# Extra warm-up matmuls on the tensor engine around each round boundary of the recurrence, with semaphore waits in front of them

A Trainium2 kernel in raw Bass, reviewed for correctness before it was run.

## The reference

~~~python
import numpy as np
import jax
import jax.numpy as jnp
def _softmax(x, axis=-1):
    return jax.nn.softmax(x, axis=axis)
def _gelu(x):
    return jax.nn.gelu(x, approximate=True)
def _silu(x):
    return jax.nn.silu(x)
def _sigmoid(x):
    return jax.nn.sigmoid(x)
def _layernorm(x, axis=-1, eps=1e-05):
    m = jnp.mean(x, axis=axis, keepdims=True)
    v = jnp.var(x, axis=axis, keepdims=True)
    return (x - m) / jnp.sqrt(v + eps)
def _scatter_add(tgt, idx, src, axis=0):
    return tgt.at[idx].add(src)
def _segment_sum(src, seg, n):
    return jax.ops.segment_sum(src, seg, n)
kernel_name = 'mk_recurrent_d1_jaxref_r8_ce7b84'
def setup_inputs(seed: int=0):
    np.random.seed(seed)
    _w = jnp.asarray
    def _L0_attn_setup():
        import jax, jax.numpy as jnp
        import numpy as np
        from jax.scipy.linalg import expm
        EPS = 1e-05
        def _layernorm(x, g, b):
            m = x.mean(-1, keepdims=True)
            v = ((x - m) ** 2).mean(-1, keepdims=True)
            return (x - m) / jnp.sqrt(v + EPS) * g + b
        H, S, K = (128, 64, 3)
        B, T = (4, 512)
        key = jax.random.key(seed)
        ks = jax.random.split(key, 12)
        sc = 0.02
        inp = {'x': jax.random.normal(ks[0], (B, T, H), jnp.float32), 'A': -jnp.abs(jax.random.normal(ks[1], (S, S), jnp.float32) * sc), 'dt_A': jnp.asarray(0.1, jnp.float32), 'B_w': jax.random.normal(ks[2], (S, H), jnp.float32) * sc, 'B_b': jnp.zeros((S,), jnp.float32), 'C_w': jax.random.normal(ks[3], (S, H), jnp.float32) * sc, 'C_b': jnp.zeros((S,), jnp.float32), 'D_w': jax.random.normal(ks[4], (H, S), jnp.float32) * sc, 'D_b': jnp.zeros((H,), jnp.float32), 'conv_w': jax.random.normal(ks[5], (H, 1, K), jnp.float32) * sc, 'conv_b': jnp.zeros((H,), jnp.float32), 'gate_w': jax.random.normal(ks[6], (2 * H, H), jnp.float32) * sc, 'gate_b': jnp.zeros((2 * H,), jnp.float32), 'ln_in_g': jnp.ones((H,), jnp.float32), 'ln_in_b': jnp.zeros((H,), jnp.float32), 'ln_st_g': jnp.ones((S,), jnp.float32), 'ln_st_b': jnp.zeros((S,), jnp.float32)}
        return inp
    _L0_attn_in = _L0_attn_setup()
    def _L0_ffn_setup():
        import jax, jax.numpy as jnp
        import numpy as np
        from jax.scipy.linalg import expm
        B, S, D, E, K, NROT = (2, 256, 128, 8, 2, 3)
        EPS = 1e-05
        def _gelu(x):
            return jax.nn.gelu(x, approximate=False)
        def _forward(x, ln_gamma, ln_beta, abel_w, abel_b, moe_gate_w, moe_gate_b, ew1, eb1, ew2, eb2, gens, gc_w, gc_b):
            residual = x
            mu = jnp.mean(x, axis=-1, keepdims=True)
            var = jnp.mean((x - mu) ** 2, axis=-1, keepdims=True)
            xn = (x - mu) * jax.lax.rsqrt(var + EPS) * ln_gamma + ln_beta
            abel_out = _gelu(xn @ abel_w + abel_b)
            logits = xn @ moe_gate_w + moe_gate_b
            topw, topi = jax.lax.top_k(logits, K)
            topw = jax.nn.softmax(topw, axis=-1)
            w_dense = jnp.sum(jax.nn.one_hot(topi, E, dtype=xn.dtype) * topw[..., None], axis=-2)
            h = _gelu(jnp.einsum('bsd,edh->ebsh', xn, ew1) + eb1[:, None, None, :])
            eo = jnp.einsum('ebsh,ehd->ebsd', h, ew2) + eb2[:, None, None, :]
            moe_out = jnp.einsum('ebsd,bse->bsd', eo, w_dense)
            for i in range(NROT):
                moe_out = moe_out @ expm(gens[i])
            combined = jnp.concatenate([abel_out, moe_out], axis=-1)
            gate = jax.nn.sigmoid(combined @ gc_w + gc_b)
            mixed = abel_out * (1.0 - gate) + moe_out * gate
            return residual + mixed
        key = jax.random.key(seed)
        ks = jax.random.split(key, 16)
        sc = 0.02
        x = jax.random.normal(ks[0], (B, S, D), jnp.float32)
        ln_gamma = 1.0 + sc * jax.random.normal(ks[1], (D,), jnp.float32)
        ln_beta = sc * jax.random.normal(ks[2], (D,), jnp.float32)
        abel_w = sc * jax.random.normal(ks[3], (D, D), jnp.float32)
        abel_b = sc * jax.random.normal(ks[4], (D,), jnp.float32)
        moe_gate_w = sc * jax.random.normal(ks[5], (D, E), jnp.float32)
        moe_gate_b = sc * jax.random.normal(ks[6], (E,), jnp.float32)
        ew1 = sc * jax.random.normal(ks[7], (E, D, 2 * D), jnp.float32)
        eb1 = sc * jax.random.normal(ks[8], (E, 2 * D), jnp.float32)
        ew2 = sc * jax.random.normal(ks[9], (E, 2 * D, D), jnp.float32)
        eb2 = sc * jax.random.normal(ks[10], (E, D), jnp.float32)
        g = sc * jax.random.normal(ks[11], (NROT, D, D), jnp.float32)
        gens = 0.5 * (g - jnp.swapaxes(g, -1, -2))
        gc_w = sc * jax.random.normal(ks[12], (2 * D, 1), jnp.float32)
        gc_b = sc * jax.random.normal(ks[13], (1,), jnp.float32)
        return dict(x=x, ln_gamma=ln_gamma, ln_beta=ln_beta, abel_w=abel_w, abel_b=abel_b, moe_gate_w=moe_gate_w, moe_gate_b=moe_gate_b, ew1=ew1, eb1=eb1, ew2=ew2, eb2=eb2, gens=gens, gc_w=gc_w, gc_b=gc_b)
    _L0_ffn_in = _L0_ffn_setup()
    _d = {'L0_attn_x': _L0_attn_in['x'], 'L0_attn_A': _L0_attn_in['A'], 'L0_attn_dt_A': _L0_attn_in['dt_A'], 'L0_attn_B_w': _L0_attn_in['B_w'], 'L0_attn_B_b': _L0_attn_in['B_b'], 'L0_attn_C_w': _L0_attn_in['C_w'], 'L0_attn_C_b': _L0_attn_in['C_b'], 'L0_attn_D_w': _L0_attn_in['D_w'], 'L0_attn_D_b': _L0_attn_in['D_b'], 'L0_attn_conv_w': _L0_attn_in['conv_w'], 'L0_attn_conv_b': _L0_attn_in['conv_b'], 'L0_attn_gate_w': _L0_attn_in['gate_w'], 'L0_attn_gate_b': _L0_attn_in['gate_b'], 'L0_attn_ln_in_g': _L0_attn_in['ln_in_g'], 'L0_attn_ln_in_b': _L0_attn_in['ln_in_b'], 'L0_attn_ln_st_g': _L0_attn_in['ln_st_g'], 'L0_attn_ln_st_b': _L0_attn_in['ln_st_b'], 'L0_ffn_ln_gamma': _L0_ffn_in['ln_gamma'], 'L0_ffn_ln_beta': _L0_ffn_in['ln_beta'], 'L0_ffn_abel_w': _L0_ffn_in['abel_w'], 'L0_ffn_abel_b': _L0_ffn_in['abel_b'], 'L0_ffn_moe_gate_w': _L0_ffn_in['moe_gate_w'], 'L0_ffn_moe_gate_b': _L0_ffn_in['moe_gate_b'], 'L0_ffn_ew1': _L0_ffn_in['ew1'], 'L0_ffn_eb1': _L0_ffn_in['eb1'], 'L0_ffn_ew2': _L0_ffn_in['ew2'], 'L0_ffn_eb2': _L0_ffn_in['eb2'], 'L0_ffn_gens': _L0_ffn_in['gens'], 'L0_ffn_gc_w': _L0_ffn_in['gc_w'], 'L0_ffn_gc_b': _L0_ffn_in['gc_b']}
    _x0 = _d['L0_attn_x']
    _d['L0_attn_x'] = jax.random.normal(jax.random.fold_in(jax.random.key(seed), 1), (8, 512, 128), dtype=_x0.dtype)
    del _x0
    return _d
def reference(L0_attn_x, L0_attn_A, L0_attn_dt_A, L0_attn_B_w, L0_attn_B_b, L0_attn_C_w, L0_attn_C_b, L0_attn_D_w, L0_attn_D_b, L0_attn_conv_w, L0_attn_conv_b, L0_attn_gate_w, L0_attn_gate_b, L0_attn_ln_in_g, L0_attn_ln_in_b, L0_attn_ln_st_g, L0_attn_ln_st_b, L0_ffn_ln_gamma, L0_ffn_ln_beta, L0_ffn_abel_w, L0_ffn_abel_b, L0_ffn_moe_gate_w, L0_ffn_moe_gate_b, L0_ffn_ew1, L0_ffn_eb1, L0_ffn_ew2, L0_ffn_eb2, L0_ffn_gens, L0_ffn_gc_w, L0_ffn_gc_b):
    def _L0_attn_ref(x, A, dt_A, B_w, B_b, C_w, C_b, D_w, D_b, conv_w, conv_b, gate_w, gate_b, ln_in_g, ln_in_b, ln_st_g, ln_st_b):
        import jax, jax.numpy as jnp
        import numpy as np
        from jax.scipy.linalg import expm
        EPS = 1e-05
        def _layernorm(x, g, b):
            m = x.mean(-1, keepdims=True)
            v = ((x - m) ** 2).mean(-1, keepdims=True)
            return (x - m) / jnp.sqrt(v + EPS) * g + b
        Bt, T, H = x.shape
        K = conv_w.shape[-1]
        pad = K // 2
        x_norm = _layernorm(x, ln_in_g, ln_in_b)
        xc = jnp.transpose(x_norm, (0, 2, 1))
        xc = jax.lax.conv_general_dilated(xc, conv_w, window_strides=(1,), padding=[(pad, pad)], dimension_numbers=('NCH', 'OIH', 'NCH'), feature_group_count=H)
        xc = xc + conv_b[None, :, None]
        x_norm = x_norm + jnp.transpose(xc, (0, 2, 1))
        gate_all = x_norm @ gate_w.T + gate_b
        gate, input_gate = (gate_all[..., :H], gate_all[..., H:])
        gate = jax.nn.sigmoid(gate)
        Bm = x_norm * jax.nn.sigmoid(input_gate) @ B_w.T + B_b
        Cm = x_norm @ C_w.T + C_b
        A_bar = expm(dt_A * A)
        def step(state, bc):
            b_t, c_t = bc
            s = state @ A_bar + b_t
            s = _layernorm(s, ln_st_g, ln_st_b)
            return (s, c_t * s)
        state0 = jnp.zeros((Bt, A.shape[0]), x.dtype)
        _, ys = jax.lax.scan(step, state0, (jnp.transpose(Bm, (1, 0, 2)), jnp.transpose(Cm, (1, 0, 2))))
        ssm = jnp.transpose(ys, (1, 0, 2))
        ssm = ssm @ D_w.T + D_b
        return ssm * gate
    def _L0_ffn_ref(x, ln_gamma, ln_beta, abel_w, abel_b, moe_gate_w, moe_gate_b, ew1, eb1, ew2, eb2, gens, gc_w, gc_b):
        import jax, jax.numpy as jnp
        import numpy as np
        from jax.scipy.linalg import expm
        B, S, D, E, K, NROT = (2, 256, 128, 8, 2, 3)
        EPS = 1e-05
        def _gelu(x):
            return jax.nn.gelu(x, approximate=False)
        def _forward(x, ln_gamma, ln_beta, abel_w, abel_b, moe_gate_w, moe_gate_b, ew1, eb1, ew2, eb2, gens, gc_w, gc_b):
            residual = x
            mu = jnp.mean(x, axis=-1, keepdims=True)
            var = jnp.mean((x - mu) ** 2, axis=-1, keepdims=True)
            xn = (x - mu) * jax.lax.rsqrt(var + EPS) * ln_gamma + ln_beta
            abel_out = _gelu(xn @ abel_w + abel_b)
            logits = xn @ moe_gate_w + moe_gate_b
            topw, topi = jax.lax.top_k(logits, K)
            topw = jax.nn.softmax(topw, axis=-1)
            w_dense = jnp.sum(jax.nn.one_hot(topi, E, dtype=xn.dtype) * topw[..., None], axis=-2)
            h = _gelu(jnp.einsum('bsd,edh->ebsh', xn, ew1) + eb1[:, None, None, :])
            eo = jnp.einsum('ebsh,ehd->ebsd', h, ew2) + eb2[:, None, None, :]
            moe_out = jnp.einsum('ebsd,bse->bsd', eo, w_dense)
            for i in range(NROT):
                moe_out = moe_out @ expm(gens[i])
            combined = jnp.concatenate([abel_out, moe_out], axis=-1)
            gate = jax.nn.sigmoid(combined @ gc_w + gc_b)
            mixed = abel_out * (1.0 - gate) + moe_out * gate
            return residual + mixed
        return _forward(x, ln_gamma, ln_beta, abel_w, abel_b, moe_gate_w, moe_gate_b, ew1, eb1, ew2, eb2, gens, gc_w, gc_b)
    x = L0_attn_x
    xn = _layernorm(x, axis=-1)
    s = _L0_attn_ref(xn, L0_attn_A, L0_attn_dt_A, L0_attn_B_w, L0_attn_B_b, L0_attn_C_w, L0_attn_C_b, L0_attn_D_w, L0_attn_D_b, L0_attn_conv_w, L0_attn_conv_b, L0_attn_gate_w, L0_attn_gate_b, L0_attn_ln_in_g, L0_attn_ln_in_b, L0_attn_ln_st_g, L0_attn_ln_st_b)
    g = _silu(_L0_ffn_ref(xn, L0_ffn_ln_gamma, L0_ffn_ln_beta, L0_ffn_abel_w, L0_ffn_abel_b, L0_ffn_moe_gate_w, L0_ffn_moe_gate_b, L0_ffn_ew1, L0_ffn_eb1, L0_ffn_ew2, L0_ffn_eb2, L0_ffn_gens, L0_ffn_gc_w, L0_ffn_gc_b))
    x = x + s * g
    return x
_drawn_inputs = setup_inputs
def setup_inputs(seed=0):
    import zlib
    import numpy as np
    out = dict(_drawn_inputs(seed))
    spreads = {'L0_attn_B_b': (0.0, 0.53),
     'L0_attn_C_b': (0.0, 0.676),
     'L0_attn_D_b': (0.0, 0.269),
     'L0_attn_conv_b': (0.0, 0.8),
     'L0_attn_gate_b': (0.0, 0.8),
     'L0_attn_ln_in_g': (1.0, 0.6),
     'L0_attn_ln_in_b': (0.0, 0.8),
     'L0_attn_ln_st_g': (1.0, 0.6),
     'L0_attn_ln_st_b': (0.0, 0.362)}
    factors = {'L0_attn_A': 8.0,
     'L0_attn_B_w': 8.0,
     'L0_attn_C_w': 3.028,
     'L0_attn_conv_w': 8.0,
     'L0_attn_gate_w': 8.0,
     'L0_ffn_ln_gamma': 8.0,
     'L0_ffn_ln_beta': 8.0,
     'L0_ffn_abel_w': 8.0,
     'L0_ffn_abel_b': 37.479,
     'L0_ffn_moe_gate_w': 8.0,
     'L0_ffn_moe_gate_b': 8.0,
     'L0_ffn_ew1': 8.0,
     'L0_ffn_eb1': 8.0,
     'L0_ffn_ew2': 8.0,
     'L0_ffn_eb2': 60.857,
     'L0_ffn_gens': 8.0,
     'L0_ffn_gc_w': 8.0}
    for name, (base, spread) in spreads.items():
        noise = np.random.default_rng([zlib.crc32(name.encode()), seed]).standard_normal(out[name].shape)
        drawn = base * np.exp(spread * noise) if base else spread * noise
        out[name] = jnp.asarray(drawn.astype(out[name].dtype))
    for name, factor in factors.items():
        out[name] = (out[name] * factor).astype(out[name].dtype)
    return out
~~~

## The kernel before

This version passed the check below.

Parts that the change does not touch are left out, as marked.

~~~python
from contextlib import ExitStack
import concourse.bass as bass
from concourse import mybir
ALU = mybir.AluOpType
ACT = mybir.ActivationFunctionType
AX_X = mybir.AxisListType.X
F32 = mybir.dt.float32
BF16 = mybir.dt.bfloat16
I32 = mybir.dt.int32
P = 128
EPS = 1e-5
SCALE_STEPS = 5
TAYLOR = 10
UNROLL = 8
ROWS = 128
HALVES = 2
SEG = 16
ROUNDS = 5
RECORDS = 5
OUT_PLACES = 5
FIRST_STEP = 12
MAGIC_ROUNDS = 2
TOLERANCE = 1e-5
ROOT_TOLERANCE = 4e-4
NEWTON_ROUNDS = 2
ds = bass.ds
ROOT_SCALE = 0.375 ** 0.5
ROOT_MAGIC = float(0x5F3759DF - 3051435)
ROOT_LINEAR = -1.25 / ROOT_SCALE
ROOT_CONST = 1.875
MAGIC_LINEAR = -1.2512444 / ROOT_SCALE
MAGIC_CONST = 1.87624543
def build(nc, I, out):
    NB, T, H = I["L0_attn_x"].shape
    S = I["L0_attn_A"].shape[0]
    E, _, F = I["L0_ffn_ew1"].shape
    NROT = I["L0_ffn_gens"].shape[0]
    K = F // P
    SUB = T // P
    NS = NB * SUB
    L = T // SEG
    W = P + 1
    RECORD = F + K * W + K + (W + 1) // 2
    Q = NS // HALVES
    HALF_TILES = Q * P * 2 // ROWS + E - 1
    HALF_ROWS = HALF_TILES * ROWS
    TILES = HALVES * HALF_TILES
    RW = P + 1
    JUNK = HALF_ROWS + 1
    CHUNK = 3
# ... lines 51 to 53 left out
    with ExitStack() as ctx:
        sems = {}
        def sem(name):
            if name not in sems:
                sems[name] = ctx.enter_context(nc.semaphore(name))
            return sems[name]
        def sb(name, shape, dt=F32):
            return ctx.enter_context(nc.sbuf_tensor(name, shape, dt))
        banks = [ctx.enter_context(nc.psum_tensor(f"bank{i}", [P, 512], F32)) for i in range(8)]
# ... lines 63 to 132 left out
        eb2_parts = nc.dram_tensor("eb2_parts", (E, 3, (W + 1) // 2), F32).ap()
# ... lines 134 to 140 left out
        X = sb("X", [P, NS, P])
# ... lines 142 to 149 left out
        CT = xaT[:, :, 0:2 * P].rearrange("p b (m n) -> p b m n", n=P)
# ... lines 151 to 162 left out
        XE, XT, EX, ET = (desk[:, i * 512:(i + 1) * 512].rearrange("p (m n) -> p m n", m=4) for i in range(4))
# ... lines 164 to 167 left out
        def buf(i):
            return fx[:, i * 512:(i + 1) * 512].rearrange("p (s h) -> p s h", s=SUB)
        values = [buf(0), buf(1), buf(6), buf(4)]
        silus = [buf(2), buf(3)]
        abel_now = buf(5)
# ... lines 173 to 176 left out
        sorted_rows = [nc.dram_tensor(f"sorted_rows{h}", (HALF_ROWS, RW), F32).ap() for h in range(HALVES)]
        token_rows = [nc.dram_tensor(f"token_rows{h}", (JUNK + 2 * Q * P, W), F32).ap() for h in range(HALVES)]
        N_W = 21
# ... lines 180 to 818 left out
        HALF = UNROLL // 2
        PER = L + 1
        PER0 = L - FIRST_STEP + 1
        BASE = PER0 + (ROUNDS - 1) * PER
# ... lines 823 to 828 left out
        def state(r, k):
            return Wst[:, k, :] if r == ROUNDS - 1 else ring[:, k % UNROLL, :]
        def cubic(dve, out, z, y, name, count, linear=ROOT_LINEAR, const=ROOT_CONST):
            dve.scalar_tensor_tensor(out=w_now, in0=z, scalar=linear, in1=z, op0=ALU.add, op1=ALU.mult).then_inc(sem("root_w"), 1)
# ... lines 833 to 841 left out
        def root(dve, r, k, prev):
# ... lines 843 to 849 left out
            else:
# ... lines 851 to 853 left out
                dve.wait_ge(sem("norm"), turn)
                if r < ROUNDS - NEWTON_ROUNDS:
                    cubic(dve, rho, z, rho, "root", turn)
                else:
                    dve.scalar_tensor_tensor(out=rho, in0=z, scalar=1.5, in1=rho, op0=ALU.add, op1=ALU.mult).then_inc(sem("root"), 1)
        def vector_step(dve, r, k, while_waiting):
# ... lines 860 to 864 left out
            if k == first:
                while_waiting()
                if r == ROUNDS - 1:
                    dve.wait_ge(sem(f"scattered{HALVES - 1}"), 16 * 2 * Q)
                dve.wait_ge(sem("product"), turn)
# ... lines 870 to 877 left out
        def vector_boundary(dve, r):
# ... lines 879 to 883 left out
            dve.tensor_scalar(ends[:, :], last, Rho[:, L:L + 1], None, ALU.mult).then_inc(sem("state_T"), 1)
            if MAGIC_ROUNDS - 1 <= r < ROUNDS - 1:
                unit = ROOT_SCALE if r + 1 < ROUNDS - NEWTON_ROUNDS else -0.5
                dve.scalar_tensor_tensor(out=guess_scale[:, 1:], in0=Rho[:, 1:], scalar=unit / S, in1=Rho[:, 1:], op0=ALU.mult, op1=ALU.mult)
                dve.scalar_tensor_tensor(out=guess_eps[:, 1:], in0=Rho[:, 1:], scalar=unit * EPS, in1=Rho[:, 1:], op0=ALU.mult, op1=ALU.mult)\
                   .then_inc(sem("guess"), 1)
            dve.wait_ge(sem("product"), turn)
            if r < 2:
# ... lines 892 to 894 left out
                dve.tensor_copy(start_now, psN).then_inc(sem("state"), 1)
            elif r < ROUNDS - 1:
                dve.wait_ge(sem("secant"), 7 * (r - 2) + 5)
                dve.tensor_tensor_reduce(sqk[:, :], secant_x, psN2, x_inverse, x_offset, ALU.mult, ALU.add, x_factor).then_inc(sem("secant"), 1)
# ... lines 899 to 904 left out
            else:
                dve.tensor_tensor(gaps[:, 0:S], psN, start_now, ALU.subtract).then_inc(sem("gap"), 1)
            if MAGIC_ROUNDS - 1 <= r < ROUNDS - 1:
                dve.wait_ge(sem("guess"), r - MAGIC_ROUNDS + 2)
        def secant_part(dve, r, k):
# ... lines 910 to 1037 left out
        gates = gi.rearrange("p b (s h) -> p b s h", s=SUB)
        abel = xT.rearrange("p b (s h) -> p b s h", s=SUB)
        outb = abel
        neg_half = sb("neg_half", [P, P])
        diagonals = experts[:, :, :].rearrange("p e r -> p (e r)")[:, 0:NB // HALVES * SUB * 2 * P]\
            .rearrange("p (n s j h) -> p n s j h", n=NB // HALVES, s=SUB, j=2)
        STEPS = (L - FIRST_STEP) + (ROUNDS - 1) * L
# ... lines 1045 to 1047 left out
        LAST = STEPS - L
        SLOTS = TILES + 3
        FIRST_SLOT = 20
        SLOT_AT = {}
# ... lines 1052 to 1055 left out
        LAST_SLOT = max(SLOT_AT)
        ABEL_AT = {0: 0, 4: 1, 8: 2, 12: 3, 16: 4, 25: 5, 43: 6, 61: 7}
        GATE_AT = {1: 0, 5: 1, 9: 2, 13: 3, 17: 4, 31: 5, 49: 6, 67: 7}
        ROWS_AT = {3: 0, 7: 1, 11: 2, 15: 3, 19: 4, 37: 5, 55: 6, 73: 7}
        C_AT = {79: 0, 85: 1, 91: 2, 97: 3, 103: 4, 109: 5, 115: 6, 121: 7}
        SCATTER_LEAD = 12
        SCATTERS_AT = {t: (2, 1, 2, 1, 2)[t % 5] for t in range(20)}
        SCATTERS_AT.update({t: 1 for t in range(20, 25)})
        SCATTERS_AT.update({t: 1 for t in range(25, 55) if t % 2 == 0})
        assert SCATTER_LEAD + sum(SCATTERS_AT.values()) == 4 * Q
        MIX_AT = [79, 86, 93, 100, 122, 127, 132, 137]
        VALUES_PER_STEP = 2
        SUMMED = NB // HALVES
# ... lines 1069 to 1084 left out
        def factor_part(dve, n, part):
# ... lines 1086 to 1093 left out
            elif part == 2:
                dve.wait_ge(sem("factor"), factors_before(n) + 2)
                dve.wait_ge(sem("abel_rows"), n + 1)
                dve.tensor_tensor(u, u, dot_h[:, mine], ALU.add).then_inc(sem("factor"), 1)
            elif n >= SUMMED:
# ... lines 1099 to 1105 left out
        def value_part(dve, n, i):
            _, _, _, a, rest_g = factors(n)
            v = values[n % 4]
            part, s = divmod(i, SUB)
            if i == 0:
# ... lines 1111 to 1119 left out
            else:
                t = dve.scalar_tensor_tensor(out=v[:, s, :], in0=abel[:, n, s, :], scalar=rest_g[:, s:s + 1], in1=v[:, s, :],
                                             op0=ALU.mult, op1=ALU.add)
                if s == SUB - 1:
                    t.then_inc(sem("ffn"), 1)
        def base_part(dve, n):
            dve.wait_ge(sem("mix_rows"), n + 1)
            dve.tensor_tensor(values[n % 4], values[n % 4], abel[:, n], ALU.add).then_inc(sem("base"), 1)
        def summed_part(dve, n, s):
            _, _, _, _, twice_g = factors(n)
            v = values[n % 4]
            if s == 0:
                dve.wait_ge(sem("factor"), factors_before(n) + 4)
# ... lines 1133 to 1138 left out
        def silu_part(dve, n):
            dve.wait_ge(sem("silu"), n + 1)
            v = values[n % 4]
            dve.scalar_tensor_tensor(out=v, in0=silus[n % 2], scalar=1.0, in1=v, op0=ALU.add, op1=ALU.mult).then_inc(sem("activated"), 1)
        def gate_part(dve, n):
# ... lines 1144 to 1147 left out
            dve.wait_ge(sem("activated"), n + 1)
            dve.scalar_tensor_tensor(out=gates[:, n], in0=gates[:, n], scalar=1.0, in1=values[n % 4], op0=ALU.add, op1=ALU.mult).then_inc(sem("mixed"), 1)
        def vector_mix(dve, n, t):
            at = t - MIX_AT[n]
# ... lines 1152 to 1172 left out
        def scalar_mix(act, n, t):
            _, u, th, _, _ = factors(n)
            v = values[n % 4]
            at = t - MIX_AT[n]
            def x_rows(first, end):
# ... lines 1178 to 1206 left out
                act.activation(silus[n % 2], v, ACT.Silu).then_inc(sem("silu"), 1)
            elif n < SUMMED and t == value_steps(n)[1]:
                act.wait_ge(sem("ffn"), n + 1)
                if n >= 2:
                    act.wait_ge(sem("activated"), n - 1)
                act.activation(silus[n % 2], v, ACT.Tanh, scale=0.5).then_inc(sem("silu"), 1)
        def state_rows(n):
            return Wst[:, n * SUB:(n + 1) * SUB, :]
        def normalise(eng, again, n):
            r = Rho[:, n * SUB + 1:(n + 1) * SUB + 1]
            eng.tensor_tensor(state_rows(n), state_rows(n), r.unsqueeze(2).broadcast_to([P, SUB, S]), ALU.mult).then_inc(sem("normalised"), 1)
        def normalise_rows(act, n):
            act.wait_ge(sem("root"), roots_before(ROUNDS - 1) + (n + 1) * SUB)
            for q in range(n * SUB, (n + 1) * SUB):
                t = act.activation(Wst[:, q, :], Wst[:, q, :], ACT.Identity, scale=Rho[:, q + 1:q + 2])
            t.then_inc(sem("normalised"), 1)
        def state_transposes(pe, again, n):
            pe.wait_ge(sem("normalised"), NB * again + n + 1)
            if again or n:
                pe.wait_ge(sem("state_affine"), NB * again + n)
            else:
                pe.wait_ge(sem("rows_T"), TILES)
            for i in range(2):
                q = 2 * n + i
                t = pe.transpose(bank_in[:, i * P:(i + 1) * P], Wst[:, 2 * q:2 * q + 2, :].rearrange("p k n -> p (k n)"), ident[:, :])
            t.then_inc(sem("cs_T"), 1)
        def state_affine(act, again, n):
            act.wait_ge(sem("cs_T"), NB * again + n + 1)
            act.activation(csT[:, 2 * n:2 * n + 2, :], bank_in[:, 0:2 * P].rearrange("p (k n) -> p k n", k=2), ACT.Identity,
                           scale=col["ln_st_g"], bias=col["ln_st_b"]).then_inc(sem("state_affine"), 1)
        def scaled_by_C(dve, again, n):
            dve.wait_ge(sem("state_affine"), NB * again + n + 1)
            cs = csT[:, 2 * n:2 * n + 2, :]
            dve.tensor_tensor(cs, cs, CT[:, n], ALU.mult).then_inc(sem("csT"), 1)
        def ssm_bank(n):
            return (bank_side, bank_pre)[n % 2]
        def ssm_product(pe, again, n):
            pe.wait_ge(sem("csT"), NB * again + n + 1)
            if again or n >= 2:
                pe.wait_ge(sem("gated_ssm"), NB * again + n - 1)
            else:
                pe.wait_ge(sem("CT_copied"), NB)
            o = ssm_bank(n)
            pe.matmul(o[:, :], ones3[:, :], D_b3, start=True, stop=False)
            for s in range(SUB):
                t = pe.matmul(o[:, s * P:(s + 1) * P], csT[:, 2 * n + s // 2, :], D_wT[:, s % 2, :], start=False, stop=(s == SUB - 1))
            t.then_inc(sem("ssm"), 1)
        def gated_ssm(dve, again, n):
            dve.wait_ge(sem("ssm"), NB * again + n + 1)
            if not again:
                dve.wait_ge(sem("mixed"), n + 1)
            dve.scalar_tensor_tensor(out=outb[:, n], in0=ssm_bank(n)[:, :].rearrange("p (s h) -> p s h", s=SUB), scalar=0.25 if n < SUMMED else 0.5,
                                     in1=gates[:, n], op0=ALU.mult, op1=ALU.mult).then_inc(sem("gated_ssm"), 1)
        def residual(pool, again, n):
            pool.wait_ge(sem("gated_ssm"), NB * again + n + 1)
            pool.tensor_tensor(outb[:, n], outb[:, n], X[:, n * SUB:(n + 1) * SUB, :], ALU.add).then_inc(sem("final_rows"), 1)
        def store(sp, again, n):
            sp.wait_ge(sem("final_rows"), NB * again + n + 1)
            sp.dma_start(out.rearrange("b (q k) h -> (b q) k h", k=L)[:, n * SUB:(n + 1) * SUB, :], outb[:, n]).then_inc(sem("out_stored"), 16)
        def vector_redo(dve):
            dve.wait_ge(sem("out_stored"), 16 * NB)
            for n in range(NB):
                normalise(dve, 1, n)
            for n in range(NB):
                scaled_by_C(dve, 1, n)
                gated_ssm(dve, 1, n)
        def tensor_redo(pe):
            for n in range(NB):
                state_transposes(pe, 1, n)
                if n:
                    ssm_product(pe, 1, n - 1)
            ssm_product(pe, 1, NB - 1)
        def scalar_redo(act):
            for n in range(NB):
                state_affine(act, 1, n)
        def pool_redo(pool):
            for n in range(NB):
                residual(pool, 1, n)
        def store_redo(sp):
            for n in range(NB):
                store(sp, 1, n)
            sp.wait_ge(sem("out_stored"), 16 * NB * 2)
        def summed_at(t):
            for n in range(SUMMED, NB):
                if 0 <= t - MIX_AT[n] < SUB:
                    return n, t - MIX_AT[n]
            return None
        def tail_at(t, first):
            n, off = divmod(t - LAST - first, SUB)
            return n if off == 0 and 0 <= n < NB else None
        with nc.Block() as block:
            @block.tensor
            def _(pe):
                def abel_pre(n):
                    if n:
                        pe.wait_ge(sem("abel_rows"), n)
                    pe.matmul(bank_pre[:, :], abel_in[:, :], xT[:, n, :], start=True, stop=True).then_inc(sem("abel_pre"), 1)
                def gate_pre(n):
                    if n:
                        pe.wait_ge(sem("abel_rows"), n)
                    pe.matmul(bank_side[:, :], ones3[:, :], gate_b3, start=True, stop=False)
                    for s in range(SUB):
                        t = pe.matmul(bank_side[:, s * P:(s + 1) * P], xaT[:, n, s * P:(s + 1) * P], gate_wT[:, 0, :], start=False, stop=(s == SUB - 1))
                    t.then_inc(sem("gate_pre"), 1)
                def abel_transposes(n):
                    pe.wait_ge(sem("abel"), n + 1)
                    pe.wait_ge(sem("gate"), n + 1)
                    for s in range(SUB):
                        o = bank_pre[:, s * W:(s + 1) * W] if s < SUB - 1 else bank_side[:, 0:W]
                        t = pe.matmul(o, abel_now[:, s, :], ident_gc[:, :], start=True, stop=True)
                    t.then_inc(sem("abel_T"), 1)
                def C_proj(n):
                    pe.wait_ge(sem("abel_rows"), NB)
                    if n:
                        pe.wait_ge(sem("CT_copied"), n)
                    pe.matmul(bank_side[:, :], C_wT[:, :, :].rearrange("p a n -> p (a n)"), xaT[:, n, :], start=True, stop=True).then_inc(sem("C_proj"), 1)
                def rows_transpose(g):
                    if g % CHUNK == 0:
                        c = g // CHUNK
                        pe.wait_ge(sem(f"rows_in{c % 3}"), 16 * (c // 3 + 1))
                    if g:
                        pe.wait_ge(sem("rows_T"), g)
                    pe.transpose(bank_in[:, 0:P], rows_in[:, g % (3 * CHUNK), 0:P], ident[:, :]).then_inc(sem("rows_seen"), 1)
                def layer1(g):
                    w, _, _, _ = record_of(g)
                    pe.wait_ge(sem(f"record{g % RECORDS}"), 16 * (g // RECORDS + 1))
                    pe.wait_ge(sem("rows_T"), g + 1)
                    for k in range(K):
                        t = pe.matmul(hidden_bank(g)[:, k * P:(k + 1) * P], w[:, k * P:(k + 1) * P], rows_T[:, g % 2, :], start=True, stop=True)
                    t.then_inc(sem("pre_hidden"), 1)
                def layer2(g):
                    _, w, _, bias = record_of(g)
                    pe.wait_ge(sem("hidden"), g + 1)
                    if g >= 2:
                        pe.wait_ge(sem("rows_copied_out"), g - 1)
                    o = out_bank(g)
                    for k in range(K):
                        pe.matmul(o, hidden[:, g % 2, k, :], w[k], start=(k == 0), stop=False)
                    pe.matmul(o, ones_all3[:, :], bias, start=False, stop=True).then_inc(sem("rows_done"), 1)
                def summed_rows(n, s):
                    if s == 0:
                        pe.wait_ge(sem(f"pulled{n % 4}"), 16 * (n // 4 + 1))
                    if (n, s) == (SUMMED, 0):
                        pe.wait_ge(sem("neg_half"), 1)
                        pe.wait_ge(sem("hidden"), TILES)
                        pe.wait_ge(sem("rows_copied_out"), TILES)
                    pe.wait_ge(sem("diagonal"), (n - SUMMED) * SUB + s + 1)
                    o = summed_bank(n)[:, s * P:(s + 1) * P]
                    pe.matmul(o, neg_half[:, :], abel[:, n, s, :], start=True, stop=False)
                    for j in range(2):
                        t = pe.matmul(o, diagonals[:, n - SUMMED, s, j, :], pulls[:, n % 4, s, j, 0:P], start=False, stop=(j == 1))
                    if s == SUB - 1:
                        t.then_inc(sem("summed"), 1)
                def keep_warm(times, bank):
                    for _ in range(times):
                        pe.matmul(banks[bank][:, :], ones_all3[:, :], bias_all3[:, 1].rearrange("p s h -> p (s h)"), start=True, stop=True)
                front_tensor(pe)
                pe.wait_ge(sem("eb2_copied"), 1)
                pe.wait_ge(sem("ew2r_ready"), E)
                pe.wait_ge(sem("bias3_ready"), 1)
                pe.wait_ge(sem("sort_tables"), 1)
                pe.wait_ge(sem("weights_loaded"), 16 * N_W)
                keep_warm(12, 2)
                for t in range(STEPS):
                    r, k, turn = round_of(t)
                    if r == ROUNDS - 2 and k == 0:
                        pe.wait_ge(sem("state_T"), turn)
                        pe.matmul(psK, shift[:, :], start_now, start=True, stop=True)
                    tensor_step(pe, turn)
                    if t < FIRST_SLOT and t not in ABEL_AT and t not in GATE_AT and t not in ROWS_AT:
                        keep_warm(2, 2)
                    elif t > LAST_SLOT and t not in C_AT and tail_at(t, 6) is None and tail_at(t, 9) is None and summed_at(t) is None:
                        if t >= MIX_AT[NB - 1]:
                            pe.wait_ge(sem("ffn"), SUMMED + 1)
                        keep_warm(4, 4 if MIX_AT[SUMMED] <= t < MIX_AT[NB - 1] else 1)
                    if t in SLOT_AT:
                        j = SLOT_AT[t]
                        if 2 <= j < TILES + 2:
                            layer1(j - 2)
                        if j < TILES:
                            rows_transpose(j)
                        if j >= 3:
                            layer2(j - 3)
                    if t in ABEL_AT:
                        abel_pre(ABEL_AT[t])
                    if t in GATE_AT:
                        gate_pre(GATE_AT[t])
                    if t in ROWS_AT:
                        abel_transposes(ROWS_AT[t])
                    if t in C_AT:
                        C_proj(C_AT[t])
                    if summed_at(t) is not None:
                        summed_rows(*summed_at(t))
                    n = tail_at(t, 6)
                    if n is not None:
                        state_transposes(pe, 0, n)
                    n = tail_at(t, 9)
                    if n is not None:
                        ssm_product(pe, 0, n)
                    if k == L - 1:
                        tensor_boundary(pe, turn + 1)
                state_transposes(pe, 0, NB - 1)
                ssm_product(pe, 0, NB - 2)
                pe.wait_ge(sem("close_col"), 1)
                pe.transpose(psF, close[:, 0:1], ident[:, :]).then_inc(sem("close_row"), 1)
                ssm_product(pe, 0, NB - 1)
                fallback(pe, tensor_round, tensor_redo)
            @block.scalar
            def _(act):
                def C_rows(n):
                    act.wait_ge(sem("C_proj"), n + 1)
                    for a in range(2):
                        half = slice(a * S, (a + 1) * S)
                        t = act.activation(CT[half, n, :, :], bank_side[half, :].rearrange("p (m a h) -> p m a h", m=2, a=2)[:, :, a, :],
                                           ACT.Identity, bias=C_b_col[half])
                    t.then_inc(sem("CT_copied"), 1)
                def abel_gelu(n):
                    act.wait_ge(sem("abel_pre"), n + 1)
                    if n:
                        act.wait_ge(sem("abel_T"), n)
                    act.activation(abel_now, bank_pre[:, :].rearrange("p (s h) -> p s h", s=SUB), ACT.Gelu, bias=abel_b_col).then_inc(sem("abel"), 1)
                def gate_tanh(n):
                    act.wait_ge(sem("gate_pre"), n + 1)
                    act.activation(gi[:, n, :], bank_side[:, :], ACT.Tanh, scale=0.5).then_inc(sem("gate"), 1)
                def abel_copies(n):
                    act.wait_ge(sem("abel_T"), n + 1)
                    three = bank_pre[:, 0:3 * W].rearrange("p (s w) -> p s w", w=W)
                    q = n * SUB
                    act.copy(abel[:, n, 0:3, :], three[:, :, 0:P])
                    act.copy(abel[:, n, 3, :], bank_side[:, 0:P])
                    act.activation(dot_h[:, q:q + 3], three[:, :, P], ACT.Identity, scale=0.5, bias=half_gc_b)
                    act.activation(dot_h[:, q + 3:q + 4], bank_side[:, P:W], ACT.Identity, scale=0.5, bias=half_gc_b).then_inc(sem("abel_rows"), 1)
                def rows_transposed(g):
                    act.wait_ge(sem("rows_seen"), g + 1)
                    if g >= 2:
                        act.wait_ge(sem("pre_hidden"), g - 1)
                    act.activation(rows_T[:, g % 2, :], bank_in[:, 0:P], ACT.Identity, scale=col["ln_gamma"], bias=col["ln_beta"]).then_inc(sem("rows_T"), 1)
                def gelus(g):
                    _, _, bias, _ = record_of(g)
                    act.wait_ge(sem("pre_hidden"), g + 1)
                    if g >= 2:
                        act.wait_ge(sem("rows_done"), g - 1)
                    for k in range(K):
                        t = act.activation(hidden[:, g % 2, k, :], hidden_bank(g)[:, k * P:(k + 1) * P], ACT.Gelu, bias=bias[:, k:k + 1])
                    t.then_inc(sem("hidden"), 1)
                def rows_copied(g):
                    act.wait_ge(sem("rows_done"), g + 1)
                    if g >= OUT_PLACES:
                        act.wait_ge(sem(f"rows_out{g % OUT_PLACES}"), 16 * (g // OUT_PLACES))
                    act.copy(rows_out[:, g % OUT_PLACES, :], out_bank(g)).then_inc(sem("rows_copied_out"), 1)
                front_scalar(act)
                act.wait_ge(sem("weights_ready"), 1)
                act.activation(neg_half[:, :], ident[:, :], ACT.Identity, scale=-0.5).then_inc(sem("neg_half"), 1)
                for t in range(STEPS + 12):
                    if t in SLOT_AT:
                        j = SLOT_AT[t]
                        if 2 <= j < TILES + 2:
                            gelus(j - 2)
                        if j < TILES:
                            rows_transposed(j)
                        if j >= 3:
                            rows_copied(j - 3)
                    if t in ABEL_AT:
                        abel_gelu(ABEL_AT[t])
                    if t in GATE_AT:
                        gate_tanh(GATE_AT[t])
                    if t in ROWS_AT:
                        abel_copies(ROWS_AT[t])
                    if t in C_AT:
                        C_rows(C_AT[t])
                    for n in range(NB):
                        scalar_mix(act, n, t)
                    n = tail_at(t, 5)
                    if n is not None and n < NB - 1:
                        normalise_rows(act, n)
                    n = tail_at(t, 6)
                    if n is not None:
                        state_affine(act, 0, n)
                fallback(act, None, scalar_redo)
            @block.vector
            def _(dve):
                def while_waiting(t):
                    for n in range(NB):
                        vector_mix(dve, n, t)
                    n = tail_at(t, 8)
                    if n is not None:
                        scaled_by_C(dve, 0, n)
                    n = tail_at(t, 11)
                    if n is not None:
                        gated_ssm(dve, 0, n)
                    n = tail_at(t, 12)
                    if n is not None:
                        residual(dve, 0, n)
                front_vector(dve)
                first_start(dve)
                for t in range(STEPS):
                    r, k, turn = round_of(t)
                    vector_step(dve, r, k, lambda: while_waiting(t))
                    secant_part(dve, r, k)
                    if k == L - 1:
                        vector_boundary(dve, r)
                normalise(dve, 0, NB - 1)
                scaled_by_C(dve, 0, NB - 2)
                vector_check(dve)
                scaled_by_C(dve, 0, NB - 1)
                for t in range(STEPS, STEPS + 12):
                    for n in range(NB):
                        vector_mix(dve, n, t)
                vector_verdict(dve)
                residual(dve, 0, NB - 3)
                gated_ssm(dve, 0, NB - 2)
                residual(dve, 0, NB - 2)
                gated_ssm(dve, 0, NB - 1)
                residual(dve, 0, NB - 1)
                fallback(dve, vector_round, vector_redo)
            @block.gpsimd
            def _(pool):
                def scatter(i):
                    h, i = divmod(i, 2 * Q)
                    q, j = h * Q + i // 2, i % 2
                    pool.indirect_dma_start(sorted_rows[h], bass.IndirectOffsetOnAxis(ap=slots[:, j, q:q + 1], axis=0), sort_rows[:, q, :], None)\
                        .then_inc(sem(f"scattered{h}"), 16)
                def row_numbers(c):
                    mine = slice(c * CHUNK, (c + 1) * CHUNK)
                    here = slice((c % 3) * CHUNK, (c % 3 + 1) * CHUNK)
                    pool.wait_ge(sem(f"rows_in{c % 3}"), 16 * (c // 3 + 1))
                    pool.tensor_tensor(token_rows_i[:, mine], row_numbers_in[:, here].squeeze(2), row_shift_i[:, mine], ALU.add)\
                        .then_inc(sem("token_rows"), 1)
                def rows_back(g):
                    h = g // HALF_TILES
                    pool.wait_ge(sem("token_rows"), g // CHUNK + 1)
                    pool.wait_ge(sem("rows_copied_out"), g + 1)
                    pool.indirect_dma_start(token_rows[h], bass.IndirectOffsetOnAxis(ap=token_rows_i[:, g:g + 1], axis=0), rows_out[:, g % OUT_PLACES, :], None)\
                        .then_inc(sem(f"rows_out{g % OUT_PLACES}"), 16)
                front_gpsimd(pool)
                pool.sem_inc(sem("stored"), 2)
                pool.wait_ge(sem("rows_cleared"), 16 * HALVES)
                pool.wait_ge(sem("slots_ready"), 1)
                for i in range(SCATTER_LEAD):
                    scatter(i)
                sent = SCATTER_LEAD
                for t in range(STEPS):
                    r, k, turn = round_of(t)
                    j = SLOT_AT.get(t - 1)
                    paced = sem("state_T") if r < MAGIC_ROUNDS else sem("product")
                    if j is not None and 3 <= j:
                        pool.wait_ge(paced, turn)
                        rows_back(j - 3)
                    for _ in range(SCATTERS_AT.get(t, 0)):
                        pool.wait_ge(paced, turn)
                        scatter(sent)
                        sent += 1
                    j = SLOT_AT.get(t)
                    if j is not None and j < TILES and j % CHUNK == 0:
                        if j == 0:
                            pool.wait_ge(sem("tiles_known"), 2)
                        row_numbers(j // CHUNK)
                fallback(pool, pool_round, pool_redo)
            @block.sync
            def _(sp):
                def fetch(g):
                    e = sp.value_load(expert_of[0:1, g:g + 1], min_val=0, max_val=E - 1)
                    if g >= RECORDS:
                        sp.wait_ge(sem("rows_done"), g - RECORDS + 1)
                    sp.dma_start(record[:, g % RECORDS], experts[:, ds(e, 1), :].squeeze(1)).then_inc(sem(f"record{g % RECORDS}"), 16)
                def load_rows(c):
                    h, t = divmod(c * CHUNK, HALF_TILES)
                    if t == 0:
                        sp.wait_ge(sem(f"scattered{h}"), 16 * 2 * Q)
                    if c >= 3:
                        sp.wait_ge(sem("rows_seen"), (c - 2) * CHUNK)
                        sp.wait_ge(sem("token_rows"), c - 2)
                    at = (c % 3) * CHUNK
                    sp.dma_start(rows_in[:, at:at + CHUNK, :], sorted_rows[h][t * ROWS:(t + CHUNK) * ROWS, :].rearrange("(c p) h -> p c h", p=P))\
                      .then_inc(sem(f"rows_in{c % 3}"), 16)
                def pull(n):
                    h, i = divmod(n, NB // HALVES)
                    if i == 0:
                        for p in range(OUT_PLACES):
                            done = len(range(p, (h + 1) * HALF_TILES, OUT_PLACES))
                            sp.wait_ge(sem(f"rows_out{p}"), 16 * done)
                    if n >= 4:
                        sp.wait_ge(sem("ffn"), n - 3)
                    first = JUNK + i * 2 * T
                    sp.dma_start(pulls[:, n % 4], token_rows[h][first:first + 2 * T, :].rearrange("(p s j) w -> p s j w", p=P, j=2)).then_inc(sem(f"pulled{n % 4}"), 16)
                front_sync(sp)
                sp.wait_ge(sem("ew1_loaded"), 16)
                sp.wait_ge(sem("ew2r_ready"), E)
                sp.wait_ge(sem("eb2_stored"), 32)
                sp.wait_ge(sem("slots_ready"), 1)
                sp.wait_ge(sem("tiles_known"), 2)
                for g in range(RECORDS):
                    fetch(g)
                for c in range(3):
                    load_rows(c)
                for g in range(TILES):
                    if g + RECORDS < TILES:
                        fetch(g + RECORDS)
                    if g % CHUNK == 0 and g // CHUNK + 3 < TILES // CHUNK:
                        load_rows(g // CHUNK + 3)
                    if g == HALF_TILES + 5:
                        for n in range(NB // HALVES):
# ... lines 1609 to 1615 left out
_INS = ["L0_attn_x", "L0_attn_A", "L0_attn_dt_A", "L0_attn_B_w", "L0_attn_B_b", "L0_attn_C_w", "L0_attn_C_b", "L0_attn_D_w",
# ... lines 1617 to 1620 left out
def kernel(**inputs):
# ... lines 1622 to 1627 left out
    for name in _INS:
# ... lines 1629 to 1632 left out
        I[name] = nc.dram_tensor(f"in_{name}", a.shape, _mybir.dt.from_np(a.dtype), kind="ExternalInput").ap()
    out = nc.dram_tensor("out_0", inputs["L0_attn_x"].shape, _mybir.dt.float32, kind="ExternalOutput").ap()
# ... lines 1635 to 1638 left out
~~~

## The change

The tensor engine goes idle at each round boundary while the vector engine prepares the next start states, so its clock can fall back. The change fills that gap with throwaway matmuls into bank 6: three before `tensor_boundary` and, in every round but the last, five after it. From round 1 on, the tensor engine first waits until the scalar engine has finished the abel work issued up to the current step. That way bank 6 can be overwritten safely.

~~~diff
--- before.py
+++ after.py
@@ -1403,9 +1403,16 @@
                     n = tail_at(t, 9)
                     if n is not None:
                         ssm_product(pe, 0, n)
                     if k == L - 1:
+                        if r:
+                            pe.wait_ge(sem("abel_rows"), sum(at <= t for at in ROWS_AT.values()))
+                            if r < 3:
+                                pe.wait_ge(sem("abel"), sum(at <= t for at in ABEL_AT.values()))
+                        keep_warm(3, 6)
                         tensor_boundary(pe, turn + 1)
+                        if r < ROUNDS - 1:
+                            keep_warm(5, 6)
                 state_transposes(pe, 0, NB - 1)
                 ssm_product(pe, 0, NB - 2)
                 pe.wait_ge(sem("close_col"), 1)
                 pe.transpose(psF, close[:, 0:1], ident[:, :]).then_inc(sem("close_row"), 1)
~~~

## The check

The check is the build for the chip, then a run in the instruction-level simulator with its race detector on. The run must end, and the outputs must be finite and agree with the reference within bounds. The ways it can end:

A. it passes
B. a data race: two accesses to the same memory (SBUF, PSUM or DRAM) that nothing orders, a PSUM bank conflict among them
C. a semaphore race: a wait that different increments can meet, or an increment or clear that is not ordered with a wait and can change what the wait sees
D. deadlock or hang: instructions wait on each other for ever, whether the build finds the cycle, the simulator stops, or the run times out
E. NaN or inf turns up in an output or on the way
F. wrong values: finite, but they differ from the reference by more than the check allows
G. a read of memory that was never written or still holds another tile's data, or an access out of bounds
H. the build refuses the kernel: no space, an operand or instruction that the hardware rules do not allow, or a check of the builder such as low-precision accumulation
I. the chip stops the program with an error

## The review, before the run

**Step numbers.** T = 512 and SEG = 16 give L = 32. With FIRST_STEP = 12 and ROUNDS = 5, STEPS = 20 + 4·32 = 148. The branch `k == L - 1` is taken at t = 19, 51, 83, 115 and 147, for r = 0 to 4.

**New waits against their increments (least trusted place).** The new line is `pe.wait_ge(sem("abel_rows"), sum(at <= t for at in ROWS_AT.values()))`.
- `ROWS_AT = {3: 0, 7: 1, ..., 73: 7}` maps step to batch. Its use, `if t in ROWS_AT: abel_transposes(ROWS_AT[t])`, confirms this.
- The steps are the keys. The values are the batch numbers 0 to 7.
- At t = 51 every value is at most 51, so the sum is 8. Counting keys would give 6: 3, 7, 11, 15, 19 and 37.

Can `abel_rows` reach 8 at t = 51?
- It is incremented once per `abel_copies(n)` on the scalar engine, behind `act.wait_ge(sem("abel_T"), n + 1)`.
- `abel_T` is incremented only by `abel_transposes` on the tensor engine.
- Batches 6 and 7 are issued there at t = 55 and t = 73, later in the same instruction stream. The semaphore can reach 6 at most.
- The tensor engine therefore waits on work that it would itself issue after the wait.

The next wait has the same error. `ABEL_AT.values()` also sums to 8 at t = 51, while only seven `abel_pre` calls have been issued (0, 4, 8, 12, 16, 25, 43). It could not be met either.

No other engine can release this. The vector engine needs `product` from the blocked `tensor_boundary`, and the scalar engine needs `abel_T`. GpSimd and sync are paced by `product`, `rows_seen` and `rows_done`. The run stops in round 1.

At r = 2, 3 and 4 the intended count really is 8, so the formula would be harmless there. At r = 0 the `if r:` skips it.

**Bank 6.** `keep_warm(…, 6)` writes all 512 columns. The bank map is not shown. Waits on exactly `abel` and `abel_rows` suggest that bank 6 is `bank_pre`. If so, two places are open.
- At t = 19, `abel_transposes(4)` writes `bank_pre`, and the unguarded `keep_warm(3, 6)` follows at once. `abel_copies(4)` reads it on the scalar engine with nothing between them. The Trainium skill's PSUM page says that two engines on one bank and quadrant collide. This would come before the hang at t = 51.
- At t = 147, `ssm_product(5)` (t = 145) has filled `bank_pre`. `gated_ssm(5)` runs on the vector engine in step 147, and the new code does not wait on `gated_ssm`.

The first is the main rival outcome: a detector that stops at the first conflicting access would report it before the hang. It depends on an unseen assignment, whereas the hang follows from visible lines under any bank map.

**Checked and safe.**
- `keep_warm` reads `ones_all3` and `bias_all3`, which are ready behind `bias3_ready`, waited for before the loop. The same operands were used before the change.
- Shape, dtype and start/stop flags match the existing `keep_warm` calls, and a full 512-column fp32 output fits one bank.
- The warm matmuls increment no semaphore, so no existing count shifts.
- Matmuls run in program order on the tensor engine, as the Trainium skill's TensorE page states. Later tensor-engine writes to bank 6 cannot be overtaken by the warm ones.
- Numerics are unchanged unless bank 6 holds live data.

**Chances.** A 2%, B 38%, C 1%, D 55%, E 1%, F 2%, G 0.5%, H 0.5%, I 0%.

Forecast: D

## The result

The version failed with a data race.

~~~text
PsumBankConflict: PSUM bank conflict (core 0): Activation READ(bank6) and the earlier PE WRITE(bank6) both use PSUM bank 6, partitions 0-31, and nothing orders them: the earlier instruction is PE instruction #483 and engine Activation is only synchronized with PE instructions through #480. Two engines may not access one 2048-byte PSUM bank within the same 32-partition quadrant at the same time, reads included and whether or not their bytes overlap (here partitions 0-127 on PE and 0-127 on Activation): the bank is one single-ported RAM per partition and the hardware does not arbitrate. On trn2 the NEFF runs to completion and NRT reports TRAINIUM_NC_ERROR_TYPE_PSUM_COLLISION (NRT_EXEC_COMPLETED_WITH_ERR, code 1004), a colliding read can return corrupted data and a colliding Activation or DVE write is mostly dropped; measured for every pairing of a PE write, an Activation read or write and a DVE read or write in one block, clean across quadrants and across banks. Order the two with a semaphore wait, or put them on different banks. (neuron-cc's scheduler fences such pairs, in a pass concourse does not run; Tile serializes the accesses to each PSUM bank.)
Prior Instruction I-689 :  PE Matmult out=[dt.float32@bank6_set:[[512, 128], [1, 512]]] in=[dt.bfloat16@bias3_set+512:[[1024, 128], [1, 512]], dt.bfloat16@ones3_set:[[128, 128], [1, 128]]] start_tensor_calc=True stop_tensor_calc=True tile_size=(128, 128) tile_position=(0, 0) 
Current Instruction I-3571 : ACT TensorCopy wait:S[abel_T]>=5 out=[dt.float32@xT_set+2048:[[4096, 128], [1, 384]]] in=[dt.float32@bank6_set:[[512, 128], [129, 3], [1, 128]]] 
~~~

## The repair

A later version passed the same check. Against the failing version:

~~~diff
--- before.py
+++ after.py
@@ -1398,26 +1398,27 @@
                     if summed_at(t) is not None:
                         summed_rows(*summed_at(t))
                     n = tail_at(t, 6)
                     if n is not None:
                         state_transposes(pe, 0, n)
                     n = tail_at(t, 9)
                     if n is not None:
                         ssm_product(pe, 0, n)
                     if k == L - 1:
-                        if r:
-                            pe.wait_ge(sem("abel_rows"), sum(at <= t for at in ROWS_AT.values()))
+                        if 0 < r < ROUNDS - 1:
+                            pe.wait_ge(sem("abel_rows"), sum(at <= t for at in ROWS_AT))
                             if r < 3:
-                                pe.wait_ge(sem("abel"), sum(at <= t for at in ABEL_AT.values()))
-                        keep_warm(3, 6)
+                                pe.wait_ge(sem("abel"), sum(at <= t for at in ABEL_AT))
+                        if r < ROUNDS - 1:
+                            keep_warm(3, 6 if r else 2)
                         tensor_boundary(pe, turn + 1)
                         if r < ROUNDS - 1:
-                            keep_warm(5, 6)
+                            keep_warm(5, 6 if r else 2)
                 state_transposes(pe, 0, NB - 1)
                 ssm_product(pe, 0, NB - 2)
                 pe.wait_ge(sem("close_col"), 1)
                 pe.transpose(psF, close[:, 0:1], ident[:, :]).then_inc(sem("close_row"), 1)
                 ssm_product(pe, 0, NB - 1)
                 fallback(pe, tensor_round, tensor_redo)
             @block.scalar
             def _(act):
                 def C_rows(n):
~~~

## Why

**Which batch.** The reading instruction carries `wait:S[abel_T]>=5`. `abel_copies(n)` waits with `act.wait_ge(sem("abel_T"), n + 1)`, so n = 4. Its input pattern `[129, 3], [1, 128]` is `three[:, :, 0:P]` with W = P + 1 = 129. Its output at `xT_set+2048` is 4·512, batch 4 of `abel`. The tool calls the bank of that read `bank6`, so `bank_pre` is bank 6.

**Which step.** `ROWS_AT` has `19: 4`. Step 19 is also the last of round 0, because STEPS starts with L − FIRST_STEP = 32 − 12 = 20 steps.

**Order of events on the tensor engine at t = 19.**
1. `abel_transposes(4)` issues four matmuls. Three of them go to `bank_pre`, and the last one increments `abel_T`.
2. None of the later branches of the step fires: 19 is not in `C_AT`, and `summed_at` and `tail_at` give nothing that early.
3. At `k == L - 1`, `if r:` is false, so both new waits are skipped.
4. `keep_warm(3, 6)` issues three matmuls, each over all 512 columns of bank 6.

The scalar engine is released by `abel_T` >= 5, which orders it after the last transpose and no further. The tool's numbers agree: Activation is synchronized through PE #480, and the conflicting write is #483, three instructions later. Its operands, `bias3_set` and `ones3_set`, are those of `keep_warm`. Besides the bank conflict, the warm matmuls use `start=True`, so they replace transposed rows that the scalar engine may not yet have copied out.

**What the repair does.** `keep_warm(3, 6 if r else 2)` removes the reported pair: in round 0 the warm matmuls go to bank 2, which the kernel already used for warming before the first slot. This is a cure. Bank 6 keeps its rows until `abel_copies(4)` has read them. `keep_warm(5, 6 if r else 2)` does the same for the second burst of round 0. Whether that burst could also race depends on the waits inside `tensor_boundary`, and the evidence does not show it.

**Other repair lines, unrelated to this message.**
- `sum(at <= t for at in ROWS_AT)` and the same form for `ABEL_AT` iterate over the steps instead of the batch numbers. At t = 51 the old sums are 8 and 8. Only six `abel_transposes` and seven `abel_pre` have been issued by then, and the missing ones come later in the same tensor stream. By this count the failing version would have hung in round 1. The run stopped earlier, so this is not run.
- `0 < r < ROUNDS - 1` and the guard on the first burst drop waits and warming from the last round. There `ssm_product(5)` fills `bank_pre` at t = 145 and `gated_ssm(5)` reads it in step 147, with no new wait covering that reader. Whether that would have raced is also not run.

The later version passed with all these lines together. No run separates them.

## On a chip

It should fail there too, though no chip run was made. The Trainium skill's PSUM page says that a tensor-engine write at the same time as a ScalarE read of one bank and quadrant raises `PSUM_COLLISION` and that colliding reads mostly return wrong data. By the code, a copy from bank 6 that starts late without colliding would still be wrong, because the warm matmuls overwrite the rows it wants. By the count under Why, the run would also hang at t = 51.

## The review in hindsight

The review named this cause exactly: at t = 19 `abel_transposes(4)` writes `bank_pre`, "the unguarded `keep_warm(3, 6)` follows at once", and `abel_copies(4)` reads with nothing between them. It also noted that this "would come before the hang at t = 51". It still forecast D, with B at 38%.

The step that went wrong is the weighing: "It depends on an unseen assignment, whereas the hang follows from visible lines under any bank map." That compares how certain each fault is. The question was which comes first, and the race is 32 steps earlier.

The bank map was left out, but visible lines identified the bank more firmly than "suggest". The change waits on `abel`, which is incremented by the Gelu whose one PSUM input is `bank_pre`. It also waits on `abel_rows`, whose copies read `bank_pre` and `bank_side`. A choice of `bank_side` would have called for a wait on `gate`. Two waits placed to guard readers of bank 6, with `if r:` skipping them in a round that has such a reader in flight, made the race the likelier first report.

The review's count for the wait at t = 51 was sound, and the repair corrects that line.

## What to carry to other kernels

When filler work is added that writes a PSUM bank, list every reader of that bank still open at each place it runs, the first and last trips included. A guard that skips the wait on some trip needs its own proof for that trip. A semaphore set by the producer before the filler does not order the reader against the filler that follows. When two run-time faults are found, place them on the same step count and ask first how likely the earlier one is, since it hides the later one if it stops the run.
